# A change to a kernel

A Trainium2 kernel in Tile for eight cores. Each change is traced through the code before it is run; then its result is given, and at the end why.

## The inputs

From the reference program:

~~~python
kernel_name = 'mk_sandwich_d1_jaxref_r4_e3824c'
~~~

The reference program's inputs, by name, type and shape, before any split over the cores:

~~~text
L0_attn_x: bfloat16 [8, 1024, 512]
L0_attn_w_project: bfloat16 [1536, 512]
L0_attn_w_out: bfloat16 [512, 512]
L0_ffn_gate_w: bfloat16 [512, 64]
L0_ffn_bias: bfloat16 [64]
L0_ffn_w_gate: bfloat16 [64, 512, 192]
L0_ffn_w_up: bfloat16 [64, 512, 192]
L0_ffn_w_down: bfloat16 [64, 192, 512]
L0_ffn_ws_gate: bfloat16 [512, 192]
L0_ffn_ws_up: bfloat16 [512, 192]
L0_ffn_ws_down: bfloat16 [192, 512]
~~~

## The kernel

This version passes the check below. Parts that the changes do not touch are left out, as marked.

~~~python
import itertools
import ml_dtypes
import numpy as np
import concourse.bass as bass
from concourse import mybir
from concourse.kernels.custom_comms.mesh import (
    tile_mesh_allgather_device,
    tile_mesh_alltoall_device,
)
F32 = mybir.dt.float32
F16 = mybir.dt.float16
BF = mybir.dt.bfloat16
I32 = mybir.dt.int32
ALU = mybir.AluOpType
AF = mybir.ActivationFunctionType
AX = mybir.AxisListType
GROUPS = [list(range(8))]
CAP = 96
TAKE = (6, 6, 6, 3, 3, 2)
EPS = 1e-5
def input_shard_spec():
    cores = ("core_a", "core_b", "hbm")
    return {
        "L0_attn_x": (None, cores, None),
        "L0_ffn_w_gate": (cores, None, None),
        "L0_ffn_w_up": (cores, None, None),
        "L0_ffn_w_down": (cores, None, None),
    }
def _tables():
    i = np.arange(128)
    big = np.zeros((128, 4, 128), np.float32)
    big[:, 0] = np.eye(128)
    big[:, 1] = (i[:, None] <= i[None, :]).astype(np.float32)
    big[:, 2] = (i[:, None] < i[None, :]).astype(np.float32)
    big[:, 3, 0] = i
    big[:, 3, 64:128] = np.arange(64)[None, :] * CAP + 1
    pid = np.zeros((8, 16), np.float32)
    pid[:, 0:8] = np.eye(8)
    pid[:, 8:16] = (np.arange(8)[:, None] * 8 + np.arange(8)[None, :]) * 64
    iot = np.zeros((128, 144), np.float32)
    iot[:, 0:CAP] = np.arange(CAP)[None, :]
    iot[:, 96] = i * 128.0
    return big.reshape(128, 512), pid, np.eye(64, dtype=np.float16), iot.astype(np.float16)
def kernel(tc, ins, outs):
    nc = tc.nc
    out = outs[0]
    x_in = ins["L0_attn_x"]
    w_project = ins["L0_attn_w_project"]
    w_out = ins["L0_attn_w_out"]
    t_big, t_pid, t_eye, t_iot = _tables()
    d_big = nc.inline_tensor(t_big, name="tab_big")
    d_b16 = nc.inline_tensor(t_big[:, 0:384].astype(np.float16), name="tab_b16")
    d_bbf = nc.inline_tensor(t_big[:, 0:128].astype(ml_dtypes.bfloat16), name="tab_bbf")
    d_iot = nc.inline_tensor(t_iot, name="tab_iot")
    d_pid = nc.inline_tensor(t_pid, name="tab_pid")
    d_eye = nc.inline_tensor(t_eye, name="tab_eye")
    X2 = nc.dram_tensor("x2_rows", [8, 8, 128, 512], F16)
    CUM = nc.dram_tensor("cum_rows", [64, 64, 128], F16)
    YE = nc.dram_tensor("ye_rows", [8, 8, CAP, 512], BF)
    pid = nc.sync.partition_id()
    from contextlib import ExitStack
    with ExitStack() as es:
        pool = lambda **kw: es.enter_context(tc.tile_pool(**kw))
        cst = pool(name="cst", bufs=1)
        big = pool(name="big", bufs=3)
        ew = pool(name="ew", bufs=1)
        wk = pool(name="wk", bufs=2)
        sm = pool(name="sm", bufs=2)
        ptp = pool(name="ptp", bufs=3)
        gp = pool(name="gp", bufs=4)
        ps_s = pool(name="ps_s", bufs=2, space=bass.MemoryType.PSUM)
        ps_a = pool(name="ps_a", bufs=1, space=bass.MemoryType.PSUM)
        ps_m = pool(name="ps_m", bufs=2, space=bass.MemoryType.PSUM)
        def misc(shape, dt, name):
            return ps_m.tile(shape, dt, name=name, tag="misc")
        x_sb = cst.tile([128, 8, 512], BF, name="x_sb")
        for p in range(4):
            nc.sync.dma_start(
                out=x_sb[:, 2 * p : 2 * p + 2, :],
                in_=x_in[2 * p : 2 * p + 2].rearrange("b t h -> t b h"),
            )
        t16 = cst.tile([128, 3, 128], F16, name="t16")
        nc.scalar.dma_start(out=t16[:], in_=d_b16[:, :].rearrange("p (a b) -> p a b", a=3))
        tbf = cst.tile([128, 128], BF, name="tbf")
        nc.scalar.dma_start(out=tbf[:], in_=d_bbf[:, :])
        wq_nat = cst.tile([64, 3, 512], BF, name="wq_nat", tag="wq_oh")
        nc.scalar.dma_start(
            out=wq_nat[:],
            in_=w_project[:, :].rearrange("(t r) h -> r t h", t=3)[bass.ds(nc.scalar.partition_id() * 64, 64)],
        )
        wo_nat = cst.tile([128, 4, 512], BF, name="wo_nat", tag="wohsh")
        nc.scalar.dma_start(out=wo_nat[:], in_=w_out[:, :].rearrange("(a p) d -> p a d", p=128))
        t32 = cst.tile([128, 128], F32, name="t32")
        iot = cst.tile([128, 144], F16, name="iot")
        id16, tri_inc, tri_str = t16[:, 0, :], t16[:, 1, :], t16[:, 2, :]
        tri_lt = tri_str
        idbf = tbf[:, :]
        iota_p, e96 = t32[:, 0:1], t32[:, 64:128]
        pidt = cst.tile([128, 16], F32, name="pidt")
        esel = cst.tile([64, 8], F16, name="esel")
        bias_t = cst.tile([128, 64], BF, name="bias_t")
        gw = cst.tile([128, 4, 64], BF, name="gw")
        wsg = cst.tile([128, 4, 2, 192], BF, name="wsg")
        wsd = cst.tile([96, 2, 512], BF, name="wsd")
        def late_loads():
            nc.sync.dma_start(out=gw[:], in_=ins["L0_ffn_gate_w"][:, :].rearrange("(c p) e -> p c e", p=128))
            nc.sync.dma_start(out=bias_t[:], in_=ins["L0_ffn_bias"][:].partition_broadcast(128))
            nc.sync.dma_start(out=wsg[:, :, 0, :], in_=ins["L0_ffn_ws_gate"][:, :].rearrange("(c p) f -> p c f", p=128))
            nc.sync.dma_start(out=wsg[:, :, 1, :], in_=ins["L0_ffn_ws_up"][:, :].rearrange("(c p) f -> p c f", p=128))
            nc.sync.dma_start(out=t32[:], in_=d_big[:, 384:512])
            nc.sync.dma_start(out=iot[:], in_=d_iot[:, :])
            nc.sync.dma_start(out=pidt[:], in_=d_pid[bass.ds(pid, 1), :].partition_broadcast(128).rearrange("p a b -> p (a b)"))
            nc.sync.dma_start(out=esel[:], in_=d_eye[:, bass.ds(pid * 8, 8)])
            nc.sync.dma_start(out=wsd[:], in_=ins["L0_ffn_ws_down"][:, :].rearrange("(a p) d -> p a d", p=96))
        ones16 = cst.tile([128, 32], F16, name="ones16")
        nc.vector.memset(ones16[:], 1.0)
        zeros64 = cst.tile([64, 16], F32, name="zeros64")
        nc.vector.memset(zeros64[:], 0.0)
        mhalf = cst.tile([128, 2], F32, name="mhalf")
        nc.gpsimd.memset(mhalf[:], -0.5)
        rcs = cst.tile([128, 8, 16], F32, name="rcs")
        XT = [big.tile([128, 8, 1024], F16, name=f"xt{p}", tag="big") for p in range(4)]
        def rstd_of(mv, n, name, pool_pow=False):
            r = sm.tile([128, n, 1], F32, name=name)
            if pool_pow:
                nc.vector.tensor_scalar_add(out=r[:], in0=mv[:, :, 1:2], scalar1=EPS)
                nc.gpsimd.tensor_tensor(out=r[:], in0=r[:], in1=mhalf[:, 0:n].unsqueeze(2), op=ALU.pow)
                return r
            v = sm.tile([128, n, 1], F32, name=name + "_v")
            t = sm.tile([128, n, 1], F32, name=name + "_t")
            nc.vector.tensor_scalar_add(out=v[:], in0=mv[:, :, 1:2], scalar1=EPS)
            ri = r[:].bitcast(I32)
            nc.vector.tensor_scalar(out=ri, in0=v[:].bitcast(I32), scalar1=1, scalar2=None, op0=ALU.logical_shift_right)
            nc.vector.tensor_scalar(out=ri, in0=ri, scalar1=-1.0, scalar2=float(0x5F1FFFF9), op0=ALU.mult, op1=ALU.add)
            for c2, c1_ in ((0.703952253, 0.703952253 * 2.38924456), (0.5, 1.5)):
                nc.vector.tensor_tensor(out=t[:], in0=r[:], in1=r[:], op=ALU.mult)
                nc.vector.scalar_tensor_tensor(out=t[:], in0=t[:], scalar=-c2, in1=v[:], op0=ALU.mult, op1=ALU.mult)
                nc.vector.scalar_tensor_tensor(out=r[:], in0=t[:], scalar=c1_, in1=r[:], op0=ALU.add, op1=ALU.mult)
            return r
        def stats(srcs, name, pool_pow=False):
            n = len(srcs)
            st = sm.tile([128, n, 6], F32, name=name + "_st")
            mv = sm.tile([128, n, 2], F32, name=name + "_mv")
            for b in range(n):
                nc.vector.bn_stats(out=st[:, b, :], in_=srcs[b])
                nc.vector.bn_aggr(out=mv[:, b, :], in_=st[:, b, :])
            return mv, rstd_of(mv, n, name + "_rs", pool_pow)
        def ln1_stats(lo, hi):
            st = sm.tile([128, hi - lo, 6], F32, name=f"l1s{lo}", bufs=1)
            mv = sm.tile([128, hi - lo, 2], F32, name=f"l1m{lo}", bufs=1)
            for b in range(lo, hi):
                nc.vector.bn_stats(out=st[:, b - lo, :], in_=x_sb[:, b, :])
                nc.vector.bn_aggr(out=mv[:, b - lo, :], in_=st[:, b - lo, :])
            return mv, rstd_of(mv, hi - lo, f"l1r{lo}")
        def ln1(p, mv, rs, o):
            xn = wk.tile([128, 2, 512], F16, name="xn", tag="h16", bufs=2)
            tp = misc([128, 2, 4, 128], F16, "xtp")
            mine = wk.tile([128, 2, 512], F16, name="mine", tag="fin", bufs=4)
            for b in range(2):
                nc.vector.tensor_scalar(
                    out=xn[:, b, :], in0=x_sb[:, 2 * p + b, :], scalar1=mv[:, o + b, 0:1], scalar2=rs[:, o + b, :],
                    op0=ALU.subtract, op1=ALU.mult,
                )
                for c in range(4):
                    nc.tensor.transpose(tp[:, b, c, :], xn[:, b, c * 128 : (c + 1) * 128], id16)
            nc.scalar.copy(mine[:, 0], tp[:, 0].rearrange("p c t -> p (c t)"))
            nc.vector.tensor_copy(mine[:, 1], tp[:, 1].rearrange("p c t -> p (c t)"))
            tile_mesh_allgather_device(
                tc, XT[p][:], mine[:].rearrange("p b f -> p (b f)"), "R p f -> S p R f", replica_groups=GROUPS, stream="x"
            )
        wT = cst.tile([128, 4, 3, 64], BF, name="wT")
        woT = cst.tile([128, 8, 512], BF, name="woT")
        def prep_weights():
            tp = misc([128, 4, 3, 64], BF, "wtp")
            for c in range(4):
                for t in range(3):
                    nc.tensor.transpose(tp[:, c, t, :], wq_nat[:, t, c * 128 : (c + 1) * 128], idbf[0:64, 0:64])
            nc.scalar.copy(wT[:], tp[:])
        def prep_wout():
            for r2 in range(4):
                tp = misc([128, 2, 4, 128], BF, "wotp")
                for i in range(2):
                    r = 2 * r2 + i
# ... lines 184 to 192 left out
        def qkv(p, res):
            xv = XT[p][:].rearrange("p r (b c t) -> p r b c t", b=2, c=4)
            qk = [wk.tile([128, 1024], F16, name=f"qk{t}") for t in range(2)]
            v = wk.tile([128, 2, 8, 64], F16, name="v")
            res.extend(qk + [v])
            def proj(t, half):
                ps = misc([128, 512], F32, "qkps")
                for c in range(4):
                    for b in range(2):
                        nc.tensor.matmul(
                            ps[64 * b : 64 * b + 64, :], lhsT=wT[:, c, t, :],
                            rhs=xv[:, 4 * half : 4 * half + 4, b, c, :],
                            start=(c == 0), stop=(c == 3),
                        )
                nc.scalar.copy(qk[t][:, half * 512 : (half + 1) * 512], ps[:])
            proj(0, 0)
            yield
            proj(1, 0)
            yield
            for half in range(2):
                ps = misc([128, 2, 4, 64], F32, "vps")
                for b in range(2):
                    for r in range(4):
                        for c in range(4):
                            nc.tensor.matmul(
                                ps[:, b, r, :], lhsT=xv[:, 4 * half + r, b, c, :], rhs=wT[:, c, 2, :],
                                start=(c == 0), stop=(c == 3),
                            )
                nc.vector.tensor_copy(v[:, :, 4 * half : 4 * half + 4], ps[:])
                yield
            proj(0, 1)
            yield
            proj(1, 1)
            yield
        def attention(p, res, oXs):
            qT, kT, v = res
            oT = wk.tile([128, 1024], F16, name="oT", bufs=1)
            steps = [(qc, j) for qc in range(2) for j in range(4 * qc + 4)]
            acc = {}
            def scores(qc, j):
                q0 = max(128 * j, 512 * qc)
                w = 512 * (qc + 1) - q0
                pt = ptp.tile([128, 4, 512], F16, name="pt")
                for pr in range(2):
                    s_ps = ps_s.tile([128, 2, 512], F32, name="s_ps")
# ... lines 238 to 247 left out
                    if 128 * j >= 512 * qc:
# ... lines 249 to 251 left out
                        )
                return pt, q0 - 512 * qc, w
            def values(qc, j, pt, c0, w):
                last = 4 * qc + 3
                if j == 0:
                    acc["o"] = ps_a.tile([128, 512], F32, name="o_ps")
                    acc["l"] = ps_a.tile([128, 512], F32, name="l_ps")
# ... lines 259 to 272 left out
                if j == last:
                    lt = wk.tile([128, 16, 32], F32, name="lt", tag="f32")
# ... lines 275 to 277 left out
                    rb = wk.tile([128, 16, 32], F32, name="rb", tag="f32")
                    nc.vector.tensor_copy(rb[:], rc.to_broadcast([128, 16, 32]))
                    rl = wk.tile([128, 512], F32, name="rl", tag="f32")
# ... lines 281 to 285 left out
            for qc, j in steps:
                cur = scores(qc, j)
                if prev is not None:
                    values(*prev)
                prev = (qc, j) + cur
                yield
            values(*prev)
            oX = wk.tile([128, 8, 128], F16, name="oX", bufs=1)
            tile_mesh_alltoall_device(
                tc, oX[:], oT[:].rearrange("p (s t) -> p s t", s=8), replica_groups=GROUPS, stream="o"
            )
            oXs.append(oX)
        def attention_safe(p, res, oXs):
            qT, kT, v = res
            oT = wk.tile([128, 1024], F16, name="oT", bufs=1)
            scale = float(1.0 / np.sqrt(32.0))
            for qc in range(2):
                o_ps = ps_a.tile([128, 512], F32, name="o_ps")
                l_ps = ps_a.tile([128, 512], F32, name="l_ps")
                for bh in range(4):
                    hs = slice(32 * bh, 32 * bh + 32)
                    for qt in range(4):
                        q0 = 512 * qc + 128 * qt
                        n = q0 // 128 + 1
                        s_ps = ps_s.tile([128, 2, 512], F32, name="s_ps")
                        sv = s_ps[:].rearrange("p a b -> p (a b)")
                        for c in range((n + 3) // 4):
                            w = min(512, 128 * n - 512 * c)
                            nc.tensor.matmul(
                                s_ps[:, c, 0:w], lhsT=qT[hs, q0 : q0 + 128], rhs=kT[hs, 512 * c : 512 * c + w],
                                start=True, stop=True,
                            )
                        nc.vector.scalar_tensor_tensor(
                            out=sv[:, q0 : q0 + 128], in0=tri_lt, scalar=-1e30, in1=sv[:, q0 : q0 + 128],
                            op0=ALU.mult, op1=ALU.add,
                        )
                        nm = sm.tile([128, 1], F32, name="nm")
                        nc.vector.tensor_reduce(out=nm[:], in_=sv[:, 0 : 128 * n], axis=AX.X, op=ALU.max)
                        nc.vector.tensor_scalar(out=nm[:], in0=nm[:], scalar1=-scale, scalar2=None, op0=ALU.mult)
                        pn = ptp.tile([128, 4, 512], F16, name="pn", tag="pt")
                        pnv = pn[:].rearrange("p a b -> p (a b)")
                        nc.scalar.activation(
                            out=pnv[:, 0 : 128 * n], in_=sv[:, 0 : 128 * n], func=AF.Exp, scale=scale, bias=nm[:]
                        )
                        tp = misc([128, 8, 128], F16, "pnt")
                        for j in range(n):
                            nc.tensor.transpose(tp[:, j, :], pnv[:, 128 * j : 128 * j + 128], id16)
                        nc.vector.tensor_copy(pnv[:, 1024 : 1024 + 128 * n], tp[:, 0:n].rearrange("p a b -> p (a b)"))
                        for j in range(n):
                            pj = pnv[:, 1024 + 128 * j : 1152 + 128 * j]
                            nc.tensor.matmul(
                                l_ps[hs, 128 * qt : 128 * qt + 128], lhsT=ones16[:], rhs=pj,
                                start=(j == 0), stop=(j == n - 1), tile_position=(0, 32 * bh), skip_group_check=True,
                            )
                        for j in range(n):
                            pj = pnv[:, 1024 + 128 * j : 1152 + 128 * j]
                            nc.tensor.matmul(
                                o_ps[hs, 128 * qt : 128 * qt + 128],
                                lhsT=v[:, bh // 2, j, 32 * (bh % 2) : 32 * (bh % 2) + 32], rhs=pj,
                                start=(j == 0), stop=(j == n - 1), tile_position=(0, 32 * bh), skip_group_check=True,
                            )
                rl = wk.tile([128, 512], F32, name="rl", tag="f32")
                nc.vector.reciprocal(rl[:], l_ps[:])
                nc.vector.tensor_tensor(out=oT[:, 512 * qc : 512 * qc + 512], in0=o_ps[:], in1=rl[:], op=ALU.mult)
                yield
            oX = wk.tile([128, 8, 128], F16, name="oX", bufs=1)
            tile_mesh_alltoall_device(
                tc, oX[:], oT[:].rearrange("p (s t) -> p s t", s=8), replica_groups=GROUPS, stream="o"
            )
            oXs.append(oX)
        t_sb = cst.tile([128, 8, 512], F32, name="t_sb")
        c1 = cst.tile([128, 8], F32, name="c1")
        inc = cst.tile([64, 64], F32, name="inc")
        exc = cst.tile([64, 64], F32, name="exc")
        slot_i = cst.tile([128, 8, 6], I32, name="slot_i")
        w_k = cst.tile([128, 8, 6], F32, name="w_k")
        kf = cst.tile([128, 8, 8], F32, name="kf")
        def post(p, oXs, xo, routed):
            oX = oXs[0]
            aps = [misc([128, 512], F32, "a_ps") for _ in range(2)]
            for r in range(8):
                for b in range(2):
                    nc.tensor.matmul(
                        aps[b][:], lhsT=oX[64 * b : 64 * b + 64, r, :], rhs=woT[64 * b : 64 * b + 64, r, :],
                        start=(r == 0), stop=(r == 7),
                    )
            mv, rs = stats([a[:] for a in aps], "l2", p < 2)
            nc.vector.tensor_tensor(
                out=c1[:, 2 * p : 2 * p + 2].unsqueeze(2), in0=mv[:, :, 0:1], in1=rs[:], op=ALU.mult
            )
            for b in range(2):
                nc.vector.scalar_tensor_tensor(
                    out=t_sb[:, 2 * p + b, :], in0=aps[b][:], scalar=rs[:, b, :], in1=x_sb[:, 2 * p + b, :],
                    op0=ALU.mult, op1=ALU.add,
                )
            yield from norm2(p, xo, routed)
        def norm2(p, xo, routed):
            mv2, rs2 = stats([t_sb[:, 2 * p + b, :] for b in range(2)], "l3", p < 2)
            xn2 = wk.tile([128, 2, 512], F16, name="xn2", tag="h16", bufs=2)
            for b in range(2):
                nc.vector.tensor_scalar(
                    out=xn2[:, b, :], in0=t_sb[:, 2 * p + b, :], scalar1=mv2[:, b, 0:1], scalar2=rs2[:, b, :],
                    op0=ALU.subtract, op1=ALU.mult,
                )
            if routed:
                tile_mesh_allgather_device(
                    tc, X2[2 * p : 2 * p + 2], xn2[:], "R p b f -> S b R p f", replica_groups=GROUPS, stream="x2"
                )
            yield -4
            tp = misc([128, 4, 2, 128], F16, "x2tp")
            for b in range(2):
                for c in range(4):
                    nc.tensor.transpose(tp[:, c, b, :], xn2[:, b, c * 128 : (c + 1) * 128], id16)
            xn2T = wk.tile([128, 4, 2, 128], F16, name="xn2T", bufs=1)
            nc.vector.tensor_copy(xn2T[:], tp[:])
            xo.append(xn2T)
            yield -1
        def router(p, xo, ro):
# ... lines 404 to 408 left out
            sc = sm.tile([128, 2, 64], F32, name="sc", bufs=3)
            nc.scalar.activation(out=sc[:], in_=lg[:], func=AF.Tanh, scale=0.5)
            nc.vector.tensor_scalar(out=sc[:], in0=sc[:], scalar1=0.5, scalar2=0.5, op0=ALU.mult, op1=ALU.add)
            sb = sm.tile([128, 2, 64], F32, name="sb")
            nc.vector.tensor_tensor(out=sb[:], in0=sc[:], in1=bias_t[:].unsqueeze(1).to_broadcast([128, 2, 64]), op=ALU.add)
            g4 = sb[:].rearrange("p b (g i) -> p (b g) i", i=8)
            hi1 = sm.tile([128, 16, 4], F32, name="hi1")
            lo1 = sm.tile([128, 16, 4], F32, name="lo1")
            V = nc.vector.tensor_tensor
# ... lines 418 to 421 left out
            while n > 1:
                n //= 2
                h2 = sm.tile([128, 16, n], F32, name=f"hi_{n}")
                l2 = sm.tile([128, 16, n], F32, name=f"lo_{n}")
                m2 = sm.tile([128, 16, n], F32, name=f"mi_{n}")
# ... lines 427 to 431 left out
            gs = sm.tile([128, 2, 8], F32, name="gs")
            V(out=gs[:].rearrange("p b g -> p (b g)").unsqueeze(2), in0=hi[:], in1=lo[:], op=ALU.add)
            cmp = sm.tile([128, 2, 8, 8], F32, name="cmp")
            V(
                out=cmp[:], in0=gs[:].unsqueeze(2).to_broadcast([128, 2, 8, 8]),
                in1=gs[:].unsqueeze(3).to_broadcast([128, 2, 8, 8]), op=ALU.is_gt,
            )
            pen = sm.tile([128, 2, 8], F32, name="pen")
            nc.vector.tensor_reduce(out=pen[:].unsqueeze(3), in_=cmp[:], axis=AX.X, op=ALU.add)
            nc.vector.tensor_scalar(out=pen[:], in0=pen[:], scalar1=3.5, scalar2=-1e30, op0=ALU.is_gt, op1=ALU.mult)
            tmp = sm.tile([128, 2, 64], F32, name="tmp")
# ... lines 443 to 446 left out
            top = sm.tile([128, 2, 8], F32, name="top")
            for b in range(2):
                nc.vector.max(out=top[:, b, :], in_=tmp[:, b, :])
            sel = sm.tile([128, 2, 64], F16, name="sel", bufs=3)
# ... lines 451 to 455 left out
            cum = sm.tile([64, 2, 128], F16, name="cum")
            nc.vector.tensor_copy(cum[:], cps[:])
            cumX = sm.tile([64, 8, 256], F16, name="cumX", bufs=1)
            tile_mesh_allgather_device(
                tc, cumX[:], cum[:].rearrange("p b t -> p (b t)"), "R p f -> S p R f", replica_groups=GROUPS, stream="c"
            )
            ro.append((sc, sel, tmp, top, cumX))
            yield -3
        def totals(p, ro):
            cumX = ro[0][4]
            V = nc.vector.tensor_tensor
            cv = cumX[:].rearrange("p r (b t) -> p b r t", b=2)
            for b in range(2):
                nc.sync.dma_start(out=CUM[:, 16 * p + 8 * b : 16 * p + 8 * b + 8, :], in_=cv[:, b])
            tot = sm.tile([64, 16], F32, name="tot")
            nc.vector.tensor_copy(tot[:].rearrange("p (b r) -> p b r", b=2), cv[:, :, :, 127])
            sl = slice(16 * p, 16 * p + 16)
            nc.vector.tensor_tensor_scan(
                out=inc[:, sl], data0=tot[:], data1=zeros64[:],
                initial=(0.0 if p == 0 else inc[:, 16 * p - 1 : 16 * p]), op0=ALU.add, op1=ALU.add,
            )
            V(out=exc[:, sl], in0=inc[:, sl], in1=tot[:], op=ALU.subtract)
            yield
        def slots(p, ro):
            sc, sel, tmp, top, _ = ro[0]
            V = nc.vector.tensor_tensor
            sl = slice(16 * p, 16 * p + 16)
            wv = sm.tile([128, 2, 64], F32, name="wv")
            V(out=wv[:], in0=sc[:], in1=sel[:], op=ALU.mult)
            ws = sm.tile([128, 2, 1], F32, name="ws")
            nc.vector.tensor_reduce(out=ws[:], in_=wv[:], axis=AX.X, op=ALU.add)
            nc.vector.reciprocal(ws[:], ws[:])
            for b in range(2):
                nc.vector.tensor_scalar(out=wv[:, b], in0=wv[:, b], scalar1=ws[:, b], scalar2=2.5, op0=ALU.mult, op1=ALU.mult)
            yield
            ob = sm.tile([64, 2, 8], F32, name="ob")
            V(
                out=ob[:], in0=exc[:, sl].rearrange("p (b r) -> p b r", b=2),
                in1=pidt[0:64, 0:8].unsqueeze(1).to_broadcast([64, 2, 8]), op=ALU.mult,
            )
            obr = sm.tile([64, 2, 1], F32, name="obr")
            nc.vector.tensor_reduce(out=obr[:], in_=ob[:], axis=AX.X, op=ALU.add)
            ob16 = sm.tile([64, 2], F16, name="ob16")
            nc.vector.tensor_scalar_min(out=ob16[:].unsqueeze(2), in0=obr[:], scalar1=1024.0)
            obb = sm.tile([64, 2, 128], F16, name="obb")
            nc.vector.tensor_copy(obb[:], ob16[:].unsqueeze(2).to_broadcast([64, 2, 128]))
            pps = misc([128, 2, 64], F32, "pps")
            for b in range(2):
                nc.tensor.matmul(pps[:, b, :], lhsT=tri_str, rhs=sel[:, b, :], start=True, stop=False)
                nc.tensor.matmul(pps[:, b, :], lhsT=obb[:, b, :], rhs=id16[0:64, 0:64], start=False, stop=True)
            vld = sm.tile([128, 2, 64], F32, name="vld")
            nc.vector.tensor_scalar(out=vld[:], in0=pps[:], scalar1=float(CAP) - 0.5, scalar2=None, op0=ALU.is_lt)
            V(out=wv[:], in0=wv[:], in1=vld[:], op=ALU.mult)
            key = sm.tile([128, 2, 64], F32, name="key")
            V(out=key[:], in0=pps[:], in1=e96.unsqueeze(1).to_broadcast([128, 2, 64]), op=ALU.add)
            V(out=vld[:], in0=vld[:], in1=sel[:], op=ALU.mult)
            V(out=key[:], in0=key[:], in1=vld[:], op=ALU.mult)
            for b in range(2):
                nc.vector.max(out=kf[:, 2 * p + b, :], in_=key[:, b, :])
            kp = kf[:, 2 * p : 2 * p + 2, 0:6]
            nc.vector.tensor_scalar(
                out=slot_i[:, 2 * p : 2 * p + 2, :], in0=kp, scalar1=1.0, scalar2=0.0, op0=ALU.subtract, op1=ALU.max
            )
            yield
            eq = sm.tile([128, 2, 6, 64], F32, name="eq", bufs=1)
            V(
                out=eq[:], in0=key[:].unsqueeze(2).to_broadcast([128, 2, 6, 64]),
                in1=kp.unsqueeze(3).to_broadcast([128, 2, 6, 64]), op=ALU.is_equal,
            )
            yield
            V(out=eq[:], in0=eq[:], in1=wv[:].unsqueeze(2).to_broadcast([128, 2, 6, 64]), op=ALU.mult)
            nc.vector.tensor_reduce(out=w_k[:, 2 * p : 2 * p + 2, :].unsqueeze(3), in_=eq[:], axis=AX.X, op=ALU.add)
            yield
        def glu(dst, g_ap, u_ap, shape, tag):
            th = wk.tile(shape, F32, name="th" + tag, bufs=1)
            nc.scalar.activation(out=th[:], in_=g_ap, func=AF.Tanh, scale=0.5)
            h1 = th
            nc.vector.scalar_tensor_tensor(out=h1[:], in0=th[:], scalar=1.0, in1=g_ap, op0=ALU.add, op1=ALU.mult)
            nc.vector.scalar_tensor_tensor(out=dst, in0=h1[:], scalar=0.5, in1=u_ap, op0=ALU.mult, op1=ALU.mult)
        def shared_h(p, xo):
            xn2T = xo[0]
            for ft in range(2):
                ps = misc([96, 2, 256], F32, "shp")
                for gu in range(2):
                    for c in range(4):
                        nc.tensor.matmul(
                            ps[:, gu, :], lhsT=wsg[:, c, gu, 96 * ft : 96 * ft + 96],
                            rhs=xn2T[:, c].rearrange("p b t -> p (b t)"), start=(c == 0), stop=(c == 3),
                        )
                glu(hsh[:, p, ft].rearrange("p b t -> p (b t)"), ps[:, 0], ps[:, 1], [96, 256], "s")
                yield
        xgT = cst.tile([128, 8, 4, CAP], F16, name="xgT")
        def dispatch(nt):
            S = CAP
            cumt = cst.tile([64, 8, 128], F16, name="cumt")
            nc.sync.dma_start(out=cumt[0:nt], in_=CUM[bass.ds(pid * 8, 8), 0:nt, :].rearrange("e i t -> i e t"))
            i16 = sm.tile([64, 2, nt], F16, name="i16")
            nc.vector.tensor_scalar_min(out=i16[:, 0, :], in0=exc[:, 0:nt], scalar1=1024.0)
            nc.vector.tensor_scalar_min(out=i16[:, 1, :], in0=inc[:, 0:nt], scalar1=1024.0)
            bps = misc([nt, 2, 8], F32, "bps")
            for a in range(2):
                nc.tensor.matmul(bps[:, a, :], lhsT=i16[:, a, :], rhs=esel[:], start=True, stop=True)
            ei = sm.tile([nt, 2, 8], F16, name="ei")
            nc.vector.tensor_copy(ei[:], bps[:])
            te = sm.tile([nt, 8, 2], F16, name="te")
            nc.vector.tensor_copy(te[:, :, 0], iot[0:nt, 96:97].to_broadcast([nt, 8]))
            nc.vector.tensor_copy(te[:, :, 1], bps[:, 0, :])
            oh = cst.tile([64, 8, S], F16, name="oh", tag="wq_oh")
            oh2 = cst.tile([64, 8, S], F16, name="oh2")
            io = iot[0:nt, 0:S].unsqueeze(1).to_broadcast([nt, 8, S])
            nc.vector.tensor_tensor(
                out=oh[0:nt], in0=io, in1=ei[:, 0, :].unsqueeze(2).to_broadcast([nt, 8, S]), op=ALU.is_ge
            )
            nc.vector.tensor_tensor(
                out=oh2[0:nt], in0=io, in1=ei[:, 1, :].unsqueeze(2).to_broadcast([nt, 8, S]), op=ALU.is_ge
            )
            nc.vector.tensor_tensor(out=oh[0:nt], in0=oh[0:nt], in1=oh2[0:nt], op=ALU.subtract)
            yield -2
            tps = misc([S, 8, 2], F32, "tps")
            for j in range(8):
                nc.tensor.matmul(tps[:, j, :], lhsT=oh[0:nt, j, :], rhs=te[:, j, :], start=True, stop=True)
            need = sm.tile([S, 8], F32, name="need")
            nc.vector.tensor_scalar(
                out=need[:].unsqueeze(2), in0=tps[:, :, 1:2], scalar1=-1.0, scalar2=iota_p[0:S], op0=ALU.mult, op1=ALU.add
            )
            tb = sm.tile([S, 8], F32, name="tb")
            nc.vector.tensor_copy(tb[:].unsqueeze(2), tps[:, :, 0:1])
            cnt = sm.tile([S, 8], F32, name="cnt")
            for h in range(2):
                cp = misc([S, 4, 128], F32, "cp")
                for i in range(4):
                    j = 4 * h + i
                    nc.tensor.matmul(cp[:, i, :], lhsT=oh[0:nt, j, :], rhs=cumt[0:nt, j, :], start=True, stop=True)
                for i in range(4):
                    j = 4 * h + i
                    jk = sm.tile([S, 128], F16, name="jk")
                    nc.vector.tensor_scalar(
                        out=jk[:], in0=cp[:, i, :], scalar1=need[:, j : j + 1], scalar2=0.0, op0=ALU.is_le, op1=ALU.add,
                        accum_out=cnt[:, j : j + 1],
                    )
            nc.vector.tensor_tensor(out=cnt[:], in0=cnt[:], in1=tb[:], op=ALU.add)
            tok = sm.tile([S, 8], I32, name="tok")
            nc.vector.tensor_scalar_min(out=tok[:], in0=cnt[:], scalar1=float(nt * 128 - 1))
            xg = cst.tile([S, 8, 512], F16, name="xg")
            xflat = X2[:, :, :, :].rearrange("b r t h -> (b r t) h")
            for j in range(8):
                nc.gpsimd.indirect_dma_start(
                    out=xg[:, j, :], out_offset=None, in_=xflat,
                    in_offset=bass.IndirectOffsetOnAxis(ap=tok[:, j : j + 1], axis=0),
                )
            xgs[:] = [xg]
            yield
        xgs = []
        wts = []
        def load_weights(part):
            if part == 0:
                wd = big.tile([96, 8, 2, 512], BF, name="wd", tag="big")
                wga = big.tile([128, 5, 2, 4, 192], BF, name="wga", tag="big")
                wgb = ew.tile([128, 3, 2, 4, 192], BF, name="wgb")
                wts.extend([wd, wga, wgb])
            wd, wga, wgb = wts
            for j in range(8):
                wgu = wga[:, j] if j < 5 else wgb[:, j - 5]
                nc.sync.dma_start(out=wgu[:, 0], in_=ins["L0_ffn_w_gate"][j].rearrange("(c p) f -> p c f", p=128))
                nc.sync.dma_start(out=wgu[:, 1], in_=ins["L0_ffn_w_up"][j].rearrange("(c p) f -> p c f", p=128))
                nc.sync.dma_start(out=wd[:, j], in_=ins["L0_ffn_w_down"][j].rearrange("(a p) d -> p a d", p=96))
        def experts():
            ye = cst.tile([CAP, 8, 512], BF, name="ye")
            xg = xgs[0]
            wd, wga, wgb = wts
            hs = {}
            def turn(j2):
                tp = ps_s.tile([128, 2, 4, 128], F16, name="xgtp", tag="s_ps")
                for i in range(2):
                    for c in range(4):
                        nc.tensor.transpose(
                            tp[:, i, c, 0:CAP], xg[:, 2 * j2 + i, c * 128 : (c + 1) * 128], id16[0:CAP, 0:CAP]
                        )
                if j2 % 2:
                    nc.vector.tensor_copy(xgT[:, 2 * j2 : 2 * j2 + 2], tp[:, :, :, 0:CAP])
                else:
                    nc.scalar.copy(xgT[:, 2 * j2 : 2 * j2 + 2], tp[:, :, :, 0:CAP])
            def up(j):
                wgu = wga[:, j] if j < 5 else wgb[:, j - 5]
                ps = misc([96, 2, 2, CAP], F32, "eps")
                for gu in range(2):
                    for ft in range(2):
                        for c in range(4):
                            nc.tensor.matmul(
                                ps[:, gu, ft, :], lhsT=wgu[:, gu, c, 96 * ft : 96 * ft + 96], rhs=xgT[:, j, c, :],
                                start=(c == 0), stop=(c == 3),
                            )
                hs[j] = wk.tile([96, 2, CAP], BF, name="he")
                glu(hs[j][:], ps[:, 0], ps[:, 1], [96, 2, CAP], "e")
            def down(j):
                dp = ps_a.tile([CAP, 512], F32, name="dps", tag=("o_ps", "l_ps")[j % 2])
                for ft in range(2):
                    nc.tensor.matmul(dp[:], lhsT=hs[j][:, ft, :], rhs=wd[:, j, ft, :], start=(ft == 0), stop=(ft == 1))
                nc.scalar.copy(ye[:, j, :], dp[:])
                lo = {1: 0, 3: 2, 5: 4, 6: 6, 7: 7}.get(j)
                if lo is not None:
                    tile_mesh_allgather_device(
                        tc, YE[:, lo : j + 1, :, :], ye[:, lo : j + 1, :], "R p j f -> S R j p f",
                        replica_groups=GROUPS, stream="y",
                    )
            turn(0)
            up(0)
            yield
            for j in range(8):
                if j % 2 == 0 and j < 6:
                    turn(j // 2 + 1)
                if j < 7:
                    up(j + 1)
                    yield
                down(j)
                yield
        def gathers(ti, n):
            yflat = YE[:, :, :, :].rearrange("r j s h -> (r j s) h")
            g = big.tile([128, 2, 6, 512], BF, name="g", tag="big") if ti % 2 == 0 else gtiles[0]
            gtiles[:] = [g]
            for k in range(n):
                nc.gpsimd.indirect_dma_start(
                    out=g[:, ti % 2, k, :], out_offset=None, in_=yflat,
                    in_offset=bass.IndirectOffsetOnAxis(ap=slot_i[:, ti, k : k + 1], axis=0),
                )
            return g
        gtiles = []
        outs_n = [0]
        def final(ti, n, g=None):
            p, b = divmod(ti, 2)
            fin = wk.tile([128, 512], BF, name="fin", tag="fin", bufs=4)
            yp = misc([128, 512], F32, "yp")
            for ft in range(2):
                nc.tensor.matmul(
                    yp[:], lhsT=hsh[:, p, ft, b, :], rhs=wsd[:, ft, :], start=(ft == 0), stop=(ft == 1 and n == 0),
                )
            for k in range(n):
                dk = gp.tile([128, 128], F16, name="dk")
                nc.vector.tensor_scalar_mul(out=dk[:], in0=id16, scalar1=w_k[:, ti, k : k + 1])
                nc.tensor.matmul(yp[:], lhsT=dk[:], rhs=g[:, b, k, :], start=False, stop=(k == n - 1))
            mv, rs = stats([yp[:]], "l4")
            cc = sm.tile([128, 1], F32, name="cc")
            nc.vector.scalar_tensor_tensor(
                out=cc[:], in0=mv[:, 0, 0:1], scalar=rs[:, 0, :], in1=c1[:, ti : ti + 1], op0=ALU.mult, op1=ALU.add
            )
            u = wk.tile([128, 512], F32, name="u", tag="f32")
            nc.vector.scalar_tensor_tensor(
                out=u[:], in0=yp[:], scalar=rs[:, 0, :], in1=t_sb[:, ti, :], op0=ALU.mult, op1=ALU.add
            )
            nc.vector.tensor_scalar(out=fin[:], in0=u[:], scalar1=cc[:], scalar2=None, op0=ALU.subtract)
            yield
            outX = (
                cst.tile([128, 8, 512], BF, name="outXa", tag="xg") if outs_n[0] % 2 == 0
                else ew.tile([128, 8, 512], BF, name="outXb", tag="wgb")
            )
            outs_n[0] += 1
            tile_mesh_allgather_device(
                tc, outX[:], fin[:], "R p f -> S p R f", replica_groups=GROUPS, stream="f"
            )
            nc.sync.dma_start(out=out[ti].rearrange("(r t) h -> t r h", t=128), in_=outX[:])
            yield
        def guard(bad):
            mm = sm.tile([128, 2], F32, name="mm", bufs=1)
            rv = rcs[:].rearrange("p a b -> p (a b)")
            nc.vector.tensor_reduce(out=mm[:, 0:1], in_=rv, axis=AX.X, op=ALU.min)
            nc.vector.tensor_reduce(out=mm[:, 1:2], in_=rv, axis=AX.X, op=ALU.max)
            nc.vector.tensor_scalar(out=mm[:, 0:1], in0=mm[:, 0:1], scalar1=1.0 / 30000.0, scalar2=None, op0=ALU.is_ge)
            ok = sm.tile([128, 2], F16, name="ok", bufs=1)
            nc.vector.scalar_tensor_tensor(
                out=ok[:, 0:1], in0=mm[:, 1:2], scalar=1000.0, in1=mm[:, 0:1], op0=ALU.is_le, op1=ALU.mult
            )
            kk = sm.tile([128, 4], F32, name="kk", bufs=1)
            nc.vector.tensor_scalar(out=kk[:, 0:1], in0=kf[:, 3, 3:4], scalar1=0.5, scalar2=None, op0=ALU.is_le)
            for i, (b, k) in enumerate(((4, 3), (5, 2))):
                nc.vector.scalar_tensor_tensor(
                    out=kk[:, i + 1 : i + 2], in0=kf[:, b, k : k + 1], scalar=0.5, in1=kk[:, i : i + 1],
                    op0=ALU.is_le, op1=ALU.mult,
                )
            nc.vector.tensor_copy(ok[:, 1:2], kk[:, 2:3])
            nc.vector.scalar_tensor_tensor(
                out=ok[0:64, 1:2], in0=inc[:, 47:48], scalar=CAP - 0.5, in1=kk[0:64, 2:3], op0=ALU.is_ge, op1=ALU.mult
            )
            fp = misc([1, 2, 16], F32, "fps")
            nc.tensor.matmul(fp[:, 0, :], lhsT=ok[:, 0:1], rhs=ones16[:, 0:16], start=True, stop=True)
            nc.tensor.matmul(fp[:, 1, :], lhsT=ok[:, 1:2], rhs=ones16[:, 0:16], start=True, stop=True)
            fs = sm.tile([1, 2, 16], F32, name="fs", bufs=1)
            nc.vector.tensor_copy(fs[:], fp[:])
            fX = sm.tile([1, 8, 32], F32, name="fX", bufs=1)
            tile_mesh_allgather_device(
                tc, fX[:], fs[:].rearrange("p a b -> p (a b)"), "R p f -> S p R f", replica_groups=GROUPS, stream="g"
            )
            yield -4
            lo = sm.tile([1, 2], F32, name="lo", bufs=1)
            nc.vector.tensor_reduce(
                out=lo[:].unsqueeze(2), in_=fX[:].rearrange("p r (a b) -> p a r b", a=2)[:, :, :, 0], axis=AX.X, op=ALU.min
            )
            nc.vector.tensor_scalar(out=lo[:], in0=lo[:], scalar1=127.5, scalar2=None, op0=ALU.is_lt)
            nc.vector.scalar_tensor_tensor(
                out=bad[:], in0=lo[:, 0:1], scalar=2.0, in1=lo[:, 1:2], op0=ALU.mult, op1=ALU.add
            )
            yield
        def whole_again():
            m0 = ln1_stats(0, 2)
            m1 = ln1_stats(2, 8)
            xs = []
            for p in range(4):
                XT[p] = big.tile([128, 8, 1024], F16, name=f"xt{p}", tag="big")
                if p == 0:
                    ln1(0, *m0, 0)
                else:
                    ln1(p, *m1, 2 * p - 2)
                r_, o_, x_, q_ = [], [], [], []
                run(qkv(p, r_), attention_safe(p, r_, o_), post(p, o_, x_, True), router(p, x_, q_), totals(p, q_))
                run(slots(p, q_), shared_h(p, x_))
            experts_again()
        def experts_again():
            wts.clear()
            load_weights(0)
            run(dispatch(64), experts())
            for ti in range(8):
                run(final(ti, 6, gathers(ti, 6)))
        def route_rest():
            x_, q_ = [], []
            run(norm2(3, x_, True), router(3, x_, q_), totals(3, q_), slots(3, q_))
            experts_again()
        step = [0]
        lanes = []
        def pri(gen, off):
            while True:
                with tc.high_priority(off):
                    r = next(gen, "end")
                if r == "end":
                    return
                yield r
        def until(n):
            yield n
        def lane(rate, *gens):
            lanes.append([rate, 0.0, 0, itertools.chain(*gens)])
        def advance(lane_):
            r = next(lane_[3], "end")
            if r == "end":
                lanes.remove(lane_)
                return False
            if r is not None:
                lane_[2] = step[0] - r if r < 0 else r
            return True
        def weave(main):
            for _ in main:
                for la in list(lanes):
                    la[1] = min(la[1] + la[0], max(la[0], 1.0) + 1.0)
                    while la[1] >= 1.0 and la[2] <= step[0]:
                        la[1] -= 1.0
                        if not advance(la):
                            break
                step[0] += 1
        def drain():
            while lanes:
                for la in list(lanes):
                    advance(la)
        def run(*gens):
            for _ in itertools.chain(*gens):
                pass
        res = [[] for _ in range(4)]
        oXs = [[] for _ in range(4)]
        xo = [[] for _ in range(4)]
        ro = [[] for _ in range(4)]
        gs = {}
        bad = sm.tile([1, 1], I32, name="bad", bufs=1)
        def gather_all():
            for ti, n in enumerate(TAKE):
                gs[ti] = gathers(ti, n)
                yield
        def finals():
            for ti, n in enumerate(TAKE):
                yield from final(ti, n, gs[ti])
        engines = {mybir.EngineType.Pool, mybir.EngineType.SP, mybir.EngineType.PE}
        HP = 400
        with tc.manual_schedule(engines=engines):
            with tc.high_priority():
                prep_weights()
                m0 = ln1_stats(0, 2)
                ln1(0, *m0, 0)
                m1 = ln1_stats(2, 8)
                for p in range(1, 4):
                    ln1(p, *m1, 2 * p - 2)
            late_loads()
            run(qkv(0, res[0]))
            prep_wout()
            hsh = cst.tile([96, 4, 2, 2, 128], BF, name="hsh", tag="wohsh")
            lane(1, qkv(1, res[1]))
            weave(attention(0, res[0], oXs[0]))
            lane(2, until(12 + 2), pri(post(0, oXs[0], xo[0], True), HP), pri(router(0, xo[0], ro[0]), HP), shared_h(0, xo[0]), pri(totals(0, ro[0]), HP))
            lane(0.7, qkv(2, res[2]))
            weave(attention(1, res[1], oXs[1]))
            load_weights(0)
            lane(
                2, until(24 + 2), pri(post(1, oXs[1], xo[1], True), HP), pri(router(1, xo[1], ro[1]), HP),
                shared_h(1, xo[1]), pri(totals(1, ro[1]), HP),
            )
            lane(0.7, qkv(3, res[3]))
            weave(attention(2, res[2], oXs[2]))
            lane(
                2, until(36 + 2), pri(post(2, oXs[2], xo[2], True), HP), pri(router(2, xo[2], ro[2]), HP),
                shared_h(2, xo[2]), pri(totals(2, ro[2]), HP), pri(dispatch(48), HP),
            )
            weave(attention(3, res[3], oXs[3]))
            drain()
            lane(1, slots(0, ro[0]), slots(1, ro[1]), slots(2, ro[2]), guard(bad))
            lane(1, pri(experts(), HP), pri(gather_all(), HP))
            lane(1, post(3, oXs[3], xo[3], False), shared_h(3, xo[3]))
            drain()
            lane(1, final(6, 0), final(7, 0), finals())
            drain()
        rv = nc.values_load(bad[0:1, 0:1], min_val=0, max_val=3)
        with tc.If(rv >= 2):
            whole_again()
        with tc.If(rv == 1):
            route_rest()
~~~

## The check

Each version is built for the chip and then run in the instruction-level simulator with its race detector on. The run must end, and the outputs must be finite and agree with the reference within bounds. A version can fail by a data race, a semaphore race, a deadlock, NaN or inf, wrong values, a read of memory that it has not written, or a refusal by the build. The simulator fills memory that was never written with NaN and refuses most reads of bytes that still belong to an earlier tile. Tile gives a tile its slot at its first write; tiles of one tag take their slots in the order in which the code first writes them, while other ready work may be reordered; a deadlock over slots is found when the kernel is built. The race detector takes semaphore waits and drains, with what follows from them, as order. Queue order serves between TensorE's matmuls and transposes, except in the row-tile case below; on another engine it does not order a compute instruction's write after an earlier compute instruction's read, whatever the distance. It also counts as data races, when nothing orders them, two engines on one PSUM bank and 32-partition quadrant, reads included; two matmuls from different row tiles of one tiling mode into one bank and quadrant; and two Pool instructions in which different Q7 cores both read or both write the same 16 partitions, the cores being counted from each operand's start partition. A wait on an engine's compute instruction covers its earlier compute instructions. Most reads of SBUF or PSUM bytes last written under another tensor's name are refused, padding included.

## Change 1, to the kernel above

~~~diff
--- before.py
+++ after.py
@@ -3,6 +3,8 @@
 import numpy as np
 import concourse.bass as bass
 from concourse import mybir
+from concourse.libnrt import PhysicalAddress
+from concourse.replica_groups import get_dma_mask_from_physical, logical_to_physical_core_id
 from concourse.kernels.custom_comms.mesh import (
     tile_mesh_allgather_device,
     tile_mesh_alltoall_device,
@@ -16,7 +18,7 @@
 AX = mybir.AxisListType
 GROUPS = [list(range(8))]
 CAP = 96
-TAKE = (6, 6, 6, 3, 3, 2)
+TAKE = (6, 6, 6, 3, 3, 2, 0, 0)
 EPS = 1e-5
 def input_shard_spec():
     cores = ("core_a", "core_b", "hbm")
@@ -681,6 +683,7 @@
             return g
         gtiles = []
         outs_n = [0]
+        out_tags = ("xg", "wgb", "ye")
         def final(ti, n, g=None):
             p, b = divmod(ti, 2)
             fin = wk.tile([128, 512], BF, name="fin", tag="fin", bufs=4)
@@ -703,17 +706,33 @@
                 out=u[:], in0=yp[:], scalar=rs[:, 0, :], in1=t_sb[:, ti, :], op0=ALU.mult, op1=ALU.add
             )
             nc.vector.tensor_scalar(out=fin[:], in0=u[:], scalar1=cc[:], scalar2=None, op0=ALU.subtract)
-            yield
-            outX = (
-                cst.tile([128, 8, 512], BF, name="outXa", tag="xg") if outs_n[0] % 2 == 0
-                else ew.tile([128, 8, 512], BF, name="outXb", tag="wgb")
-            )
-            outs_n[0] += 1
-            tile_mesh_allgather_device(
-                tc, outX[:], fin[:], "R p f -> S p R f", replica_groups=GROUPS, stream="f"
-            )
-            nc.sync.dma_start(out=out[ti].rearrange("(r t) h -> t r h", t=128), in_=outX[:])
-            yield
+            return fin
+        def send(items):
+            bufs = []
+            for ti, fin in items:
+                tag = out_tags[outs_n[0] % len(out_tags)]
+                outs_n[0] += 1
+                pl = ew if tag == "wgb" else cst
+                bufs.append(pl.tile([128, 8, 512], BF, name=f"outX_{tag}", tag=tag))
+            with tc.collective(
+                replica_groups=GROUPS, shared_outs=[o[:] for o in bufs], sems=len(items), stream="f"
+            ) as cc:
+                for arm in tc.SwitchCoreId([mybir.EngineType.Pool]):
+                    rank = arm.logical % 8
+                    first = arm.logical - rank
+                    phys = [logical_to_physical_core_id(first + r, arm.node_id_4) for r in range(8)]
+                    masks = [get_dma_mask_from_physical(q, phys[0]) for q in phys]
+                    to = PhysicalAddress.from_phys(phys[0], node_id=arm.node_id_4)
+                    for n, (ti, fin) in enumerate(items):
+                        cc.remote_dma(
+                            bufs[n][:, rank, :], fin[:], remote_sem=cc.sems[n], pid=to.pnc, routing_id=to.rid,
+                            dma_engine_mask=masks[rank],
+                        )
+                    if rank == 0:
+                        for n in range(len(items)):
+                            cc.wait_inc(cc.sems[n], sum(bin(m).count("1") for m in masks), acquire=[bufs[n][:]])
+            for n, (ti, fin) in enumerate(items):
+                nc.sync.dma_start(out=out[ti].rearrange("(r t) h -> t r h", t=128), in_=bufs[n][:])
         def guard(bad):
             mm = sm.tile([128, 2], F32, name="mm", bufs=1)
             rv = rcs[:].rearrange("p a b -> p (a b)")
@@ -767,17 +786,29 @@
                 r_, o_, x_, q_ = [], [], [], []
                 run(qkv(p, r_), attention_safe(p, r_, o_), post(p, o_, x_, True), router(p, x_, q_), totals(p, q_))
                 run(slots(p, q_), shared_h(p, x_))
-            experts_again()
         def experts_again():
             wts.clear()
             load_weights(0)
             run(dispatch(64), experts())
-            for ti in range(8):
-                run(final(ti, 6, gathers(ti, 6)))
+            outputs((6,) * 8)
+        def outputs(take):
+            g, fin = {}, {}
+            def need(ti):
+                if take[ti] and ti not in g:
+                    g[ti] = gathers(ti, take[ti])
+            order = [(6, 7), (0, 1), (2, 3), (4, 5)]
+            for n, pair in enumerate(order):
+                for ti in pair:
+                    need(ti)
+                for ti in pair:
+                    if len(take) > ti:
+                        fin[ti] = final(ti, take[ti], g.get(ti))
+                if n < 3:
+                    need(order[n + 1][0])
+                send([(ti, fin[ti]) for ti in pair])
         def route_rest():
             x_, q_ = [], []
             run(norm2(3, x_, True), router(3, x_, q_), totals(3, q_), slots(3, q_))
-            experts_again()
         step = [0]
         lanes = []
         def pri(gen, off):
@@ -821,13 +852,6 @@
         ro = [[] for _ in range(4)]
         gs = {}
         bad = sm.tile([1, 1], I32, name="bad", bufs=1)
-        def gather_all():
-            for ti, n in enumerate(TAKE):
-                gs[ti] = gathers(ti, n)
-                yield
-        def finals():
-            for ti, n in enumerate(TAKE):
-                yield from final(ti, n, gs[ti])
         engines = {mybir.EngineType.Pool, mybir.EngineType.SP, mybir.EngineType.PE}
         HP = 400
         with tc.manual_schedule(engines=engines):
@@ -861,13 +885,14 @@
             weave(attention(3, res[3], oXs[3]))
             drain()
             lane(1, slots(0, ro[0]), slots(1, ro[1]), slots(2, ro[2]), guard(bad))
-            lane(1, pri(experts(), HP), pri(gather_all(), HP))
+            lane(1, pri(experts(), HP))
             lane(1, post(3, oXs[3], xo[3], False), shared_h(3, xo[3]))
             drain()
-            lane(1, final(6, 0), final(7, 0), finals())
-            drain()
+            outputs(TAKE)
         rv = nc.values_load(bad[0:1, 0:1], min_val=0, max_val=3)
         with tc.If(rv >= 2):
             whole_again()
-        with tc.If(rv == 1):
+        with tc.If(rv == 0):
             route_rest()
+        with tc.If(rv >= 0):
+            experts_again()
~~~

### Trace

1. The diff, hunk by hunk.
- Imports: `PhysicalAddress`, `get_dma_mask_from_physical`, `logical_to_physical_core_id`.
- `TAKE`: from 6 to 8 entries, the last two 0.
- `out_tags = ("xg", "wgb", "ye")`: the tags the output tiles rotate through.
- `final`: both yields, the gather and the store go; it returns `fin`.
- `send(items)`: allocates `outX_*` tiles, opens one collective, sends every core's `fin` by `remote_dma`, waits on rank 0, then stores to `out`.
- `whole_again` and `route_rest`: lose their call of `experts_again`.
- `outputs(take)`: replaces `gather_all`, `finals` and the `final` loops, with pairs (6,7), (0,1), (2,3), (4,5).
- Tail: `route_rest` runs at `rv == 0`, `experts_again` at `rv >= 0`.

2. Is `final` still a generator, so that `fin[ti]` would hold an unrun generator? Both of its `yield` lines are removed and the printed body has no other. The call therefore runs at once and returns the tile. `finals`, which iterated it, and `gather_all` are removed with their uses in the lanes.

3. Matmul flags in `final`. For ti=6 in the first pass n=0: `stop=(ft == 1 and n == 0)` closes the group at the second `wsd` matmul. For ti=0, n=6: the last `dk` matmul has `stop=(k == n - 1)`. The group is complete in both cases. For n=0, `g.get(6)` is None and the loop over k never reads it.

4. Gather tiles. First pass: pair (6,7) gathers nothing; `need(0)` makes a new `g`. Trip 1: `need(1)` is odd and uses `gtiles[0]`, the tile of 0; both finals follow, then `need(2)` makes the next. The last pair (4,5) has `n < 3` false. With `(6,) * 8`: 6 makes a tile, 7 shares it, then 0 makes another only after both finals are issued. Never does an odd ti meet a tile of another pair. Tag `big` has 3 slots: after wd and wga come g's, each taking the slot of a tile whose readers were all issued earlier. No cycle is formed.

5. Output slots. Counter 0 to 7 in the first pass gives (xg, wgb), (ye, xg), (wgb, ye), (xg, wgb); the second pass starts at 8, giving (ye, xg), (wgb, ye), (xg, wgb), (ye, xg). The two tags of a pair always differ, so no pair holds one slot twice. Sizes per partition: outX is 8*512*2 = 8192 bytes; xg and ye are 8192, wgb 3*2*4*192*2 = 9216. The pools do not grow. The second `load_weights` rewrites tag wgb after the stores of the first pass, which Tile orders by release. `fin` uses 2 tiles per pair out of 4 slots.

6. Control flow. `bad` is 2*(first sum low) + (second sum low). At 0, which the fast path expects, `route_rest` now runs `norm2(3)`, the router, totals and slots for p=3, reading `t_sb[:, 6:8]` written by `post(3)`, and `inc[:, 47:48]` written by totals(2). Then `experts_again` writes all eight outputs again with 64 blocks. That recomputes the same result in full, so values should agree. At 1, routing for p=3 is missing: `xs` are not routed, and `slot_i[:, 6]` was never written. Would the inputs give 1? The printed code does not settle it; TAKE is fitted to inputs where 0 is expected. At 2 or 3 `whole_again` precedes the experts. So this leaves a possible fault only for unusual inputs.

7. Semaphores in `send`. There is one per item, `cc.sems[n]`. Each core issues item n towards core 0 with `dma_engine_mask=masks[rank]`; rank 0 waits for the sum of the set bits of all eight masks. The eight senders name distinct rows, `bufs[n][:, rank, :]`, so no two writes overlap. The sum matches if each engine in a mask adds one, in line with the Trainium skill's DMA page, where each participating engine's last descriptor posts a +1; for remote DMAs with masks the skill does not say. The two items have separate semaphores, so neither wait can be met by the other's increments.

8. Who writes `bufs[n]` on each core? `to = PhysicalAddress.from_phys(phys[0], ...)` stands outside any test of rank, so every one of the eight `remote_dma` calls lands on core 0. Core 0 receives rows 0 to 7 and waits with `acquire=[bufs[n][:]]`. Cores 1 to 7 receive nothing: no other line writes `bufs[n]`. The removed line was `tile_mesh_allgather_device(tc, outX[:], fin[:], ...)`, which filled `outX` on all cores.

9. Who reads it? `nc.sync.dma_start(out=out[ti].rearrange(...), in_=bufs[n][:])` stands after the collective, outside the `if rank == 0` and outside the SwitchCoreId arms. It therefore runs on all eight cores. On core 3, first pair: `bufs[0]` has tag xg, and its slot held the `xg` tile [96, 8, 512], written by the indirect gathers in partitions 0 to 95; partitions 96 to 127 were not covered by `xg`. The store reads 128 partitions of `outX_xg`: bytes last written as `xg`, and others not written by that tile. `bufs[1]` likewise holds the gate and up weights of `wgb`.

10. Could something close step 9? `shared_outs=[o[:] for o in bufs]` declares the tiles to the collective, which gives Tile an ordering; it moves no bytes. Nothing in the arms of ranks 1 to 7 waits for or writes the buffers. A store that only core 0's result needs would still be executed on the others, and the check refuses most reads of bytes last written under another tensor's name. The remaining doubt is whether the declaration counts as a write in the simulator, or whether only core 0 is held to the rule; the printed lines do not say so.

11. Bodies of attention, router, scores, values and prep_wout are partly left out and unchanged; nothing here rests on them.

12. Weighing. The certain-on-every-schedule fault is the store on cores 1 to 7 reading `outX_xg` and `outX_wgb` that only core 0 receives; it is met at the first `send`, before the tail. The `rv == 1` gap is input-dependent and later. The forecast is a refused read of memory still holding another tile's data, with some doubt about how `shared_outs` is treated.

Verdict before the run: it reads memory that it has not written, or goes out of bounds (chance of passing: 27 in 100).

### Result

The version read memory that it had not written, or went out of bounds.

~~~text
concourse.bass_interp.WorkerFailure: Worker process crashed during simulation: 4 (exit code 1), 5 (exit code 1), 6 (exit code 1), 7 (exit code 1), 8 (exit code 1)
Worker 4 raised RuntimeError: Attempt to read data for sbuf tensor outX_xg_2992 (id: 343) accessed memory that's potentially conflicting with
- xg_2390 (line 601, id: 261)
(The other workers' errors are in this exception's `raised`, and on stderr.)
~~~

## Trying a fix

Steps 8 and 9 found it: Worker 4's `outX_xg_2992` is the unfilled `bufs[0]`, over `xg_2390`. Every core stores, so every core needs all eight rows. Step 6's gap is mended too: at `rv == 1` pair 3 must be routed before the experts run again.

~~~diff
--- before.py
+++ after.py
@@ -722,14 +722,14 @@
                     first = arm.logical - rank
                     phys = [logical_to_physical_core_id(first + r, arm.node_id_4) for r in range(8)]
-                    masks = [get_dma_mask_from_physical(q, phys[0]) for q in phys]
-                    to = PhysicalAddress.from_phys(phys[0], node_id=arm.node_id_4)
+                    masks = [get_dma_mask_from_physical(q, phys[rank]) for q in phys]
                     for n, (ti, fin) in enumerate(items):
-                        cc.remote_dma(
-                            bufs[n][:, rank, :], fin[:], remote_sem=cc.sems[n], pid=to.pnc, routing_id=to.rid,
-                            dma_engine_mask=masks[rank],
-                        )
-                    if rank == 0:
-                        for n in range(len(items)):
-                            cc.wait_inc(cc.sems[n], sum(bin(m).count("1") for m in masks), acquire=[bufs[n][:]])
+                        for q in phys:
+                            to = PhysicalAddress.from_phys(q, node_id=arm.node_id_4)
+                            cc.remote_dma(
+                                bufs[n][:, rank, :], fin[:], remote_sem=cc.sems[n], pid=to.pnc, routing_id=to.rid,
+                                dma_engine_mask=get_dma_mask_from_physical(phys[rank], q),
+                            )
+                    for n in range(len(items)):
+                        cc.wait_inc(cc.sems[n], sum(bin(m).count("1") for m in masks), acquire=[bufs[n][:]])
             for n, (ti, fin) in enumerate(items):
                 nc.sync.dma_start(out=out[ti].rearrange("(r t) h -> t r h", t=128), in_=bufs[n][:])
@@ -893,6 +893,6 @@
         with tc.If(rv >= 2):
             whole_again()
-        with tc.If(rv == 0):
+        with tc.If(rv == 1):
             route_rest()
-        with tc.If(rv >= 0):
+        with tc.If(rv >= 1):
             experts_again()
~~~

Each core now receives eight rows of 128 partitions per buffer and its store waits for them, so the old `xg` bytes are replaced. No tile or semaphore is added. The risks are the count, if a remote send does not add one per mask bit, the sixteen sends per pair over masks not used before, and the hand-over of a buffer between collectives. A pass is more likely than not. Chance of passing: 62 in 100.

The patched version passed the check.

The run confirms that the stores read filled buffers once all cores receive; it was not run on a chip. The patch cures the fault but gives up sending to core 0 alone, and the rerun at `rv == 0`. "every core needs all eight rows" holds only while every core stores: keeping the store off cores 1 to 7 would also end the read there. No run tested the tail hunk alone, so it is not proven.

## Why change 1 failed

The check's text gives the rule: most reads of SBUF or PSUM bytes last written under another tensor's name are refused. Before the change `tile_mesh_allgather_device` filled `outX` on every core, ahead of every core's store. Where an arm announces no count, the join only pads the count, and padding moves no bytes.

On a chip (not run) cores 1 to 7 would really copy stale bytes into `out`. Whether that spoils the result depends on whose `out` counts, which the printed code does not settle.

The trace in hindsight. Steps 8 and 9 decided it. One slip stands in step 6, "`xs` are not routed": `xs` is an unused list in `whole_again`; what `rv == 1` lacks is the routing of batches 6 and 7, `X2[6:8]` and their `slot_i`. Steps 1, 7 and 8 also say that rank 0 waits at `cc.wait_inc`: that call only declares the count and holds no engine, and it is the later read of `bufs[n]` by the store that waits for it; the verdict does not turn on this. The result settles the doubt of step 10: `shared_outs` did not count as a write, and cores other than the receiver are held to the rule. The second fault of step 6 was not reached by the failing run; the patched version does not have it, because `route_rest` runs at `rv == 1` again, followed by `experts_again` at `rv >= 1`.

To carry over. When an allgather is replaced by sends to one core, check that every later reader of the receive buffer runs only on that core, or that the other cores get the bytes some other way; a reused tag leaves an older tile's bytes on them.
